# A change to a kernel

A Trainium2 kernel in raw Bass. Each change is traced through the code before it is run; then its result is given, and at the end why.

## The inputs

The reference program's inputs, by name, type and shape:

~~~text
x: float32 [8, 56, 128]
ctx_1024: float32 [8, 1500, 128]
g_xattn: float32 [2]
g_ffn: float32 [2]
L0_xattn_Wq: float32 [128, 128]
L0_xattn_bq: float32 [128]
L0_xattn_Wk: float32 [128, 128]
L0_xattn_bk: float32 [128]
L0_xattn_Wv: float32 [128, 128]
L0_xattn_bv: float32 [128]
L0_xattn_Wo: float32 [128, 128]
L0_xattn_bo: float32 [128]
L0_ffn_W1: float32 [512, 128]
L0_ffn_b1: float32 [512]
L0_ffn_W2: float32 [128, 512]
L0_ffn_b2: float32 [128]
L1_xattn_gamma_x: float32 [128]
L1_xattn_beta_x: float32 [128]
L1_xattn_gamma_l: float32 [128]
L1_xattn_beta_l: float32 [128]
L1_xattn_Wq: float32 [128, 512]
L1_xattn_Wkv: float32 [128, 1024]
L1_xattn_Wo: float32 [512, 128]
L1_ffn_weight: float32 [128, 128]
L1_ffn_bias: float32 [128]
~~~

## The kernel

This version passes the check below. Parts that the changes do not touch are left out, as marked.

~~~python
from contextlib import ExitStack
import numpy as np
import concourse.bass as bass
from concourse import mybir
F32 = mybir.dt.float32
F16 = mybir.dt.float16
ALU = mybir.AluOpType
ACT = mybir.ActivationFunctionType
AX = mybir.AxisListType
B, Q, S, D = 8, 56, 1500, 128
KP = 125
NC = S // KP
NB = 500
NJ = S // NB
CJ = NC // NJ
T = B * Q // 112
H0, G0 = 16, 4
GQ = (H0 // G0) * Q
H1, DH1 = 8, 64
NP1 = H1 // 2
HQ1 = H1 * Q
# ... lines 22 to 27 left out
SEG = 16
# ... lines 29 to 31 left out
START = [(0, w) for w in ("T0", "T1", "T2", "K0", "K1", "K2", "V0", "V1", "V2")] \
    + [(1, w) for w in ("T0", "T1", "T2")] \
    + [(1, "K0"), (0, "N0"), (1, "K1"), (0, "N1"), (1, "K2"), (0, "N2"), (0, "N3")]
# ... lines 35 to 46 stand in the diff
        self.first = isinstance(self.n, int) and self.n == 0
    def next(self, k=1):
        return Batch(self.i + (self.s + k) // self.w, (self.s + k) % self.w, self.w)
# ... lines 50 to 52 left out
def build(nc, x, ctx_in, g_xattn, g_ffn, w0q, b0q, w0k, b0k, w0v, b0v, w0o, b0o, f0w1, f0b1, f0w2,
          f0b2, gam_x, bet_x, gam_l, bet_l, w1q, w1kv, w1o, f1w, f1b, tables, cos_t, sin_t, out):
    with ExitStack() as ctx:
        def sb(name, shape, dt=F32):
            return ctx.enter_context(nc.sbuf_tensor(name, shape, dt))
        def sem(name):
            return ctx.enter_context(nc.semaphore(name))
        banks = ctx.enter_context(nc.psum_tensor("banks", [128, 8, 512], F32))
        misc = banks[:, 0, :]
        max_bank = [banks[:, 1, :], banks[:, 2, :]]
        acc = banks[:, 3, :]
        st_bank = [banks[:, 4:6, :], banks[:, 6:8, :]]
        ring = max_bank
        score4 = banks[:, 4:8, :]
        ident = sb("ident", [128, 128])
        ones = sb("ones", [128, 128])
# ... lines 69 to 77 left out
        nrm_t = sb("nrm_t", [128, B * Q])
        stats = sb("stats", [128, NC, 6])
        mv = sb("mv", [128, T, 2])
# ... lines 81 to 87 stand in the diff
        w2t = sb("w2t", [128, NF, D])
        w3t = sb("w3t", [128, D])
        sc3 = sb("sc3", [128, 4])
# ... lines 91 to 96 left out
        ctx_nat = [sb(f"ctx_nat{s}", [128, NC, D]) for s in range(2)]
        amax = sb("amax", [128, 8])
        arena = sb("arena", [128, ARENA])
        def carve(at, shape, dt=F32):
            n = int(np.prod(shape))
            words = n if dt == F32 else n // 2
            v = arena[:, at:at + words]
            if dt != F32:
                v = v.bitcast(dt)
            names = " ".join("abcd"[:len(shape)])
            if len(shape) > 1:
                v = v.rearrange(f"p ({names}) -> p {names}", **dict(zip("abcd", shape)))
            return v, at + words
        at = 0
        qs, at = carve(at, (G0, B, GQ), F16)
        q_hi, at = carve(at, (B, 4, Q), F16)
        q_lo, at = carve(at, (B, 4, Q), F16)
# ... lines 114 to 121 left out
        v, at = carve(at, (NC, D))
        raw_ctx = ctx_nat + [v]
        ctx_t, at = carve(at, (S,))
        k_hi, at = carve(at, (S,), F16)
        k_lo, at = carve(at, (S,), F16)
        for _ in range(3):
            v, at = carve(at, (2, 448))
            pt.append(v)
        max3, at = carve(at, (2 * G0, NJ))
        max1, at = carve(at, (2 * G0,))
        nmax, at = carve(at, (2 * G0, 4), F16)
        neg_diag = []
        for _ in range(2):
            v, at = carve(at, (4, 112), F16)
            neg_diag.append(v)
        sums, at = carve(at, (2 * GQ,))
        rsum0, at = carve(at, (GQ,))
        attn0, at = carve(at, (GQ,))
        qmask, at = carve(at, (B, Q))
        end_a = at
        at = 0
        xn = []
        for _ in range(2):
            v, at = carve(at, (NC, D))
            xn.append(v)
        x_hi, at = carve(at, (S,), F16)
        x_lo, at = carve(at, (S,), F16)
        kr0, at = carve(at, (NP1, SK))
        ux = []
        for _ in range(2):
            v, at = carve(at, (S,))
            ux.append(v)
        us = []
# ... lines 155 to 160 stand in the diff
        kr1, at = carve(at, (NP1, SK))
        prob = []
        for _ in range(2):
            v, at = carve(at, (SK,))
            prob.append(v)
        prob_t, at = carve(at, (NC + 1, HQ1))
        end_c = at
        atm, at = carve(max(late, end_a), (4, B, Q))
        hid, at = carve(at, (NF, B * Q))
        end_b = at
        kr = [kr0, kr1]
        at = max(end_c, end_b)
        pxa, at = carve(at, (H1, B, Q))
        q1, kl = (pxa[:, k:k + NP1].rearrange("p a b q -> p a (b q)") for k in (0, NP1))
        lat_nat = raw[:, 0:2, :].rearrange("p a b -> p (a b)").rearrange("p (b d) -> p b d", b=B)
        lat_s, qp = [], []
        for _ in range(2):
# ... lines 178 to 181 left out
        smax, at = carve(at, (8,))
        rsum1, at = carve(at, (2, NP1))
        rinv1, at = carve(at, (NP1,))
        rdiag = nrm_t[:].rearrange("p (a b) -> p a b", a=NP1)
        rb = tmp[:, 0:HQ1]
        var_c, at = carve(at, (6, NC))
        assert at <= ARENA
        x_in, w_in, row_in, tab_in = sem("x_in"), sem("w_in"), sem("row_in"), sem("tab_in")
        wb_in, wk_in, rope_in = sem("wb_in"), sem("wk_in"), sem("rope_in")
        ctx_a = [sem(f"ctx_a{s}") for s in range(WA)]
        ctx_c = [sem(f"ctx_c{s}") for s in range(2)]
# ... lines 193 to 196 left out
        gates_done = sem("gates_done")
        rstd_ready, rstd_ctx = sem("rstd_ready"), sem("rstd_ctx")
        vec = sem("vec")
        pe_part = sem("pe_part")
        qb_done = sem("qb_done")
        misc_full, misc_free = sem("misc_full"), sem("misc_free")
        khi_done = sem("khi_done")
        max_full, max_free = sem("max_full"), sem("max_free")
        max_comb, nmd_done, rows_full = sem("max_comb"), sem("nmd_done"), sem("rows_full")
        st_done, exp_done, pv_done = sem("st_done"), sem("exp_done"), sem("pv_done")
# ... lines 207 to 214 stand in the diff
        pvc_done, pxa_done = sem("pvc_done"), sem("pxa_done")
        rinv_done, diag_done = sem("rinv_done"), sem("diag_done")
        block = ctx.enter_context(nc.Block())
        x_tok = x.rearrange("(t u) q d -> (u q) t d", u=2)
        out_tok = out.rearrange("(t u) q d -> (u q) t d", u=2)
        ctx_dram = ctx_in.rearrange("b (p c) d -> b p c d", c=NC)
        def use_at(at, n, what):
# ... lines 222 to 235 stand in the diff
        PARTS = ["tok0", "q0", "gsum", "w1t", "w2t", "w3t", "proj0", "tok1", "hid0", "hid1", "hid2", "hid3",
                 "ffn0", "tok2", "q1_0", "q1_1", "q1_2", "q1_3", "kl_0", "kl_1", "kl_2", "kl_3",
                 "out0", "out1", "out2", "out3", "proj1", "tok3", "lin"]
        part = {name: k + 1 for k, name in enumerate(PARTS)}
# ... lines 240 to 243 left out
        def _(dve):
# ... lines 245 to 253 left out
            def norm_tokens(k, src, name=None):
# ... lines 255 to 257 left out
                for t in range(T):
                    ins = dve.bn_aggr(mv[0:112, t, :], stats[0:112, t, :])
# ... lines 260 to 262 left out
                for t in range(T):
                    ins = dve.tensor_scalar(nrm[:, t, :], src[:, t, :], mv[0:112, t, 0:1], rstd[0:112, t:t + 1],
                                            ALU.subtract, ALU.mult)
                step(ins, name)
            def residual(bank, bias, gate):
# ... lines 268 to 270 left out
                step(dve.scalar_tensor_tensor(out=tok[:], in0=t3, scalar=tg[0:112, gate:gate + 1], in1=tok[:],
                                              op0=ALU.mult, op1=ALU.add))
            def round_clip(v, factor, low, high, name=None):
                step(dve.tensor_scalar(v, v, factor, ROUND, ALU.mult, ALU.add))
# ... lines 275 to 281 stand in the diff
            step(dve.tensor_copy(nrm_t[:], max_bank[0][:, 0:448]), "nrm_t0")
            dve.wait_ge(w_in, 11 * SEG)
            dve.wait_ge(tab_in, SEG)
            dve.wait_ge(pe_part, part["q0"])
# ... lines 286 to 290 left out
            def k_lo_a(b, j):
                cols_j = slice(j * NB, (j + 1) * NB)
# ... lines 293 to 358 left out
            step(dve.tensor_scalar(sc3[:, 2:3], sc3[:, 1:2], 1.0 / 127.0, None, ALU.mult))
            step(dve.reciprocal(sc3[:, 3:4], sc3[:, 2:3]))
            round_clip(raw[:, 2, 0:D], sc3[:, 3:4], -128.0, 127.0)
# ... lines 362 to 368 stand in the diff
                dve.wait_ge(st_step, 4 * b.n + 1)
                sm, sd, sv, mean, va = (var_c[0:KP, k, :] for k in range(5))
                st = stats[0:KP]
                dve.tensor_tensor(sm, st[:, :, 1], st[:, :, 4], ALU.add)
# ... lines 373 to 401 stand in the diff
                    dve.wait_ge(add_done, NP1 * b.n + a - 1)
# ... lines 403 to 428 stand in the diff
            step(dve.tensor_copy(w2t[:].rearrange("p f d -> p (f d)"), max_bank[1]))
# ... lines 430 to 442 stand in the diff
            for j in range(NJ):
                rotate_c(first, 0, j)
            dve.wait_ge(pe_part, part["tok1"])
# ... lines 446 to 448 left out
            dve.wait_ge(pe_part, part["ffn0"])
# ... lines 450 to 462 left out
            for a in range(NP1):
                dve.wait_ge(pe_part, part[f"q1_{a}"])
                tick(dve.tensor_scalar(q1[:, a, :], hid_bank[a][:, 0:448], DH1 ** -0.5, None, ALU.mult), f"q1_{a}")
            for a in range(NP1):
# ... lines 467 to 500 stand in the diff
            dve.wait_ge(pe_part, part["proj1"])
            step(dve.scalar_tensor_tensor(out=tok[:], in0=banks[0:112, 0, :].rearrange("p (t d) -> p t d", t=T),
# ... lines 503 to 508 left out
            scale = amax[0:112, T:2 * T].unsqueeze(2).broadcast_to([112, T, D])
# ... lines 510 to 521 left out
        def _(sp):
# ... lines 523 to 529 left out
            first, second = Batch(0, 0), Batch(0, 1)
            sp.dma_start(tok[:], x_tok).then_inc(x_in, SEG)
            load_ctx_a(first)
            sp.dma_start(table[:], tables).then_inc(tab_in, SEG)
            for k, w in enumerate((w0q, w0k, w0v, w0o)):
                sp.dma_start(w0[:, k, :], w).then_inc(w_in, SEG)
            for k, v in enumerate((b0q, b0k, b0v)):
                sp.dma_start(cols[:, k:k + 1], v.rearrange("(p a) -> p a", a=1)).then_inc(w_in, SEG)
            for t in range(NF):
                sp.dma_start(cols[:, 3 + t:4 + t], f0b1[t * D:(t + 1) * D].rearrange("(p a) -> p a", a=1))\
                  .then_inc(w_in, SEG)
# ... lines 541 to 546 stand in the diff
                         f0w1.rearrange("(t p) d -> p t d", p=128)).then_inc(wb_in, SEG)
            sp.dma_start(raw[:, 1, :], f0w2).then_inc(wb_in, SEG)
            sp.dma_start(raw[:, 2, 0:D], f1w).then_inc(wb_in, SEG)
            sp.dma_start(w1q_sb[:], w1q).then_inc(wb_in, SEG)
            sp.dma_start(w1v_sb[:], w1kv[:, 512:1024]).then_inc(wb_in, SEG)
            sp.dma_start(w1o_sb[:], w1o.rearrange("(t p) d -> p t d", p=128)).then_inc(wb_in, SEG)
            sp.wait_ge(vec, at_vec["q_split"])
            for g in range(G0):
                for r, part in enumerate((q_hi, q_hi, q_lo)):
                    sp.dma_start(qs[32 * r:32 * r + 32, g, :, :],
                                 part[32 * g:32 * g + 32].rearrange("p b h q -> p b (h q)")).then_inc(qs_in, SEG)
            for b in (first, second):
                sp.wait_ge(misc_free, use_at(None, b.n, "K2") + 1)
                stack_keys(b)
                if b.first:
                    sp.dma_start(tmp[:], w1kv[:, 0:512]).then_inc(wk_in, SEG)
            with sp.Fori(0, (B - 2) // WA) as i:
                for s in range(WA):
# ... lines 565 to 571 stand in the diff
                      .then_inc(us_in[a % 2], SEG)
            sp.wait_ge(atm_done, B)
# ... lines 574 to 580 stand in the diff
            for s in range(2):
                sp.dma_start(lat_nat[KP - Q:KP].rearrange("p (t u) d -> p t u d", u=2)[:, :, s, :],
                             nrm[Q * s:Q * s + Q, :, :]).then_inc(lat_in, SEG)
# ... lines 584 to 593 left out
        def _(pool):
# ... lines 595 to 632 left out
            diagonals(batch_a_of(B - 1))
            def power_c(b):
# ... lines 635 to 652 stand in the diff
                q = q1[:, :, :].rearrange("p a (b q) -> p a b q", q=Q)
                k = kl[:, :, :].rearrange("p a (b q) -> p a b q", q=Q)
                pool.tensor_copy(qp[b.s][0:64, :, 0:Q], q[0:64, :, b.n, :]).then_inc(copies, 1)
                pool.wait_ge(copies, 4 * b.n + 1)
                pool.tensor_copy(qp[b.s][64:128, :, Q:2 * Q], q[64:128, :, b.n, :]).then_inc(copies, 1)
                pool.wait_ge(copies, 4 * b.n + 2)
                pool.tensor_copy(kr[b.s][:, :, S:SK], k[:, :, b.n, :]).then_inc(copies, 1)
# ... lines 660 to 695 stand in the diff
            def transpose_tokens(bank, k):
                pe.wait_ge(vec, at_vec[f"nrm{k}"])
                for t in range(T):
                    mm = pe.transpose(bank[:, t * 112:(t + 1) * 112], nrm[:, t, :], ident[0:112, 0:112])
# ... lines 700 to 812 left out
            for t in range(NF):
                mm = pe.transpose(max_bank[0][:, t * D:(t + 1) * D], raw[:, 0, t * D:(t + 1) * D], ident[:])
            mm.then_inc(pe_part, 1)
            for t in range(NF):
                mm = pe.transpose(max_bank[1][:, t * D:(t + 1) * D], raw[:, 1, t * D:(t + 1) * D], ident[:])
            mm.then_inc(pe_part, 1)
            pe.transpose(misc[:, 0:D], raw[:, 2, 0:D], ident[:])
            pe.matmul(misc[:, D:2 * D], ones[:], raw[:, 2, D:2 * D], start=True, stop=True).then_inc(pe_part, 1)
# ... lines 821 to 838 stand in the diff
                                       start=(n == 0), stop=(n == 2))
                mm.then_inc(ring_full, 1)
            pe.wait_ge(atm_done, B)
            for t in range(T):
                for h in range(4):
                    mm = pe.matmul(banks[0:112, 4, t * D:(t + 1) * D], atm[:, h, 2 * t:2 * t + 2, :].rearrange("p b q -> p (b q)"), w0[:, 3, :],
                                   start=(t == 0 and h == 0), stop=(h == 3), skip_group_check=True)
            mm.then_inc(pe_part, 1)
# ... lines 847 to 876 left out
            for a in range(NP1):
                pe.wait_ge(vec, at_vec[f"q1_{a}"])
                for n, (w, v) in enumerate(((wk_hi, 0), (wk_hi, 1), (wk_lo, 0))):
                    mm = pe.matmul(hid_bank[a][:, 0:448], w[:, a * D:(a + 1) * D], lat_split[v],
                                   start=(n == 0), stop=(n == 2))
                mm.then_inc(pe_part, 1)
            def scores_c(b, p):
                if p == 0:
                    pe.wait_ge(copies, 4 * (b.n + 1))
                pe.wait_ge(add_done, NP1 * b.n + p + 1)
                pe.wait_ge(exp1_done, NP1 * b.n + p)
                for k in range(4):
# ... lines 889 to 938 stand in the diff
                               pxa[:, h, :, :].rearrange("p b q -> p (b q)"), start=True, stop=True,
                               skip_group_check=True)
                if h % 2:
                    mm.then_inc(pe_part, 1)
            pe.wait_ge(vec, at_vec["out3"])
            for t in range(T):
                for a in range(NP1):
                    mm = pe.matmul(banks[0:112, 0, t * D:(t + 1) * D], hid[:, a, t * 112:(t + 1) * 112],
                                   w1o_sb[:, a, :], start=(t == 0 and a == 0), stop=(a == NP1 - 1),
                                   skip_group_check=True)
            mm.then_inc(pe_part, 1)
            transpose_tokens(banks[:, 1, :], 3).then_inc(pe_part, 1)
            pe.wait_ge(vec, at_vec["nrm_t3"])
            for t in range(T):
                mm = pe.matmul(banks[0:112, 2, t * D:(t + 1) * D], nrm_t[:, t * 112:(t + 1) * 112], w3t[:],
                               start=(t == 0), stop=True, skip_group_check=True)
# ... lines 955 to 961 stand in the diff
                act.wait_ge(misc_full, use + 1)
                if kind == "T":
                    act.activation(ctx_t[:, j * NB:(j + 1) * NB], misc[:, 0:NB], ACT.Copy).then_inc(misc_free, 1)
                elif kind == "K":
                    if j == 0 and not b.first:
                        act.wait_ge(ks_in[b.s - 1], 3 * G0 * SEG * (b.i + (1 if b.s else 0)))
                    act.activation(k_hi[:, j * NB:(j + 1) * NB], misc[:, 0:NB], ACT.Identity,
                                   bias=cols[:, 1:2]).then_inc(khi_done, 1)
# ... lines 970 to 984 left out
            def batch_a(b, left=2):
# ... lines 986 to 997 left out
                act.activation(sums, acc[:, 0:2 * GQ], ACT.Copy).then_inc(acc_free, 1)
            first, second = batch_a_of(0), batch_a_of(1)
# ... lines 1000 to 1002 left out
            with act.Fori(0, (B - 2) // WA) as i:
                for s in range(WA):
                    batch_a(Batch(i, s, WA))
# ... lines 1006 to 1022 stand in the diff
                       .then_inc(t_free, 1)
# ... lines 1024 to 1060 stand in the diff
        "L1_xattn_Wq", "L1_xattn_Wkv", "L1_xattn_Wo", "L1_ffn_weight", "L1_ffn_bias"]
def shape_constants():
    f = np.arange(128)
# ... lines 1064 to 1085 left out
~~~

## The check

Each version is built for the chip and then run in the instruction-level simulator with its race detector on. The run must end, and the outputs must be finite and agree with the reference within bounds. A version can fail by a data race, a semaphore race, a deadlock, NaN or inf, wrong values, a read of memory that it has not written, or a refusal by the build. The simulator fills memory that was never written with NaN and refuses most reads of bytes that still belong to an earlier tile.

## Change 1, to the kernel above

~~~diff
--- before.py
+++ after.py
@@ -35,12 +35,14 @@
 USES = [place[c] for c in range(NC) for place in (PRE, POST) if c in place]
 USES_LAST = [w for w in USES if w[0] in "VN"]
 PIECES = 2 * G0 * NJ
-SLOTS = [["S1", "T00", "X0", "T01", "X1", "T02", "X2", "T03", "K00"],
-         ["S2", "K01", "T10", "K02", "T11", "K10", "T12", "K11", "T13", "K12"],
-         ["S3", "T20", "K20", "T21", "K21", "T22", "K22", "T23", "K30"],
-         ["S0", "T30", "K31", "T31", "K32", "T32", "T33"]]
+EARLY = ["S1", "T00", "X0", "T01", "X1", "P0", "T02", "X2", "P1", "T03", "P2", "K00", "P3", "P4", "P5", "P6",
+         "S2", "T10", "K01", "T11", "P7", "K02", "P8", "P9", "T12", "K10", "T13", "P10", "K11", "P11", "P12", "R"]
+LATE = ["S3", "T20", "K12", "T21", "P0", "P1", "P2", "K20", "T22", "P3", "K21", "T23", "P4", "K22", "P5", "P6",
+        "S0", "T30", "K30", "T31", "P7", "P8", "K31", "T32", "P9", "K32", "T33", "P10", "P11", "P12", "R"]
 ARENA = 40900
-RING = 16
+RING = 15
+TURNS = 18
+HALF = H1 * Q // 2
 class Batch:
     def __init__(self, i, s, w=2):
         self.i, self.s, self.w, self.n = i, s, w, w * i + s
@@ -81,7 +83,7 @@
         var = sb("var", [128, 16])
         rstd = sb("rstd", [128, 16])
         w0 = sb("w0", [128, 4, D])
-        cols = sb("cols", [128, 8])
+        cols = sb("cols", [128, 9])
         rows = sb("rows", [128, 7, D])
         raw = sb("raw", [128, 3, 512])
         w1t = sb("w1t", [128, F])
@@ -155,6 +157,10 @@
         for _ in range(2):
             v, at = carve(at, (S,))
             us.append(v)
+        x_full = []
+        for _ in range(2):
+            v, at = carve(at, (NB,))
+            x_full.append(v)
         cos_sb, at = carve(at, (S,))
         sin_sb, at = carve(at, (S,))
         late = at
@@ -207,8 +213,8 @@
         acc_free, norm_step, atm_done = sem("acc_free"), sem("norm_step"), sem("atm_done")
         b_act = sem("b_act")
         xhat_done, gam_done, l2_done = sem("xhat_done"), sem("gam_done"), sem("l2_done")
-        st_step, xhi_done = sem("st_step"), sem("xhi_done")
-        ring_full, ring_free = sem("ring_full"), sem("ring_free")
+        st_step, xfull_done, xlo_done = sem("st_step"), sem("xfull_done"), sem("xlo_done")
+        ring_full, rot_done = sem("ring_full"), sem("rot_done")
         copies, add_done = sem("copies"), sem("add_done")
         s_done, smax_done, exp1_done = sem("s_done"), sem("smax_done"), sem("exp1_done")
         t_full, t_free = sem("t_full"), sem("t_free")
@@ -222,14 +228,17 @@
             if at is None:
                 return START.index((n, what))
             return len(START) + len(USES) * at.n + (USES_LAST if isinstance(at.n, int) else USES).index(what)
+        def ring_pos(what):
+            return int(what[1]) if what[0] == "X" else 3 + 3 * int(what[1]) + int(what[2])
         def ring_at(b, what):
-            k = {"X": lambda: int(what[1]), "K": lambda: 3 + 3 * int(what[1]) + int(what[2]),
-                 "R": lambda: 15 + RING}[what[0]]()
-            return k if b.first and what != "R" else RING * b.n - 1 + k
+            return RING * b.n + ring_pos(what)
         def ring_bank(b, what):
-            k = {"X": lambda: int(what[1]), "K": lambda: 3 + 3 * int(what[1]) + int(what[2]),
-                 "R": lambda: 15}[what[0]]()
-            return ring[k % 2] if b.first and what != "R" else ring[(k + 1) % 2]
+            return ring[(b.s + ring_pos(what)) % 2]
+        def turn_at(b, slots, what):
+            k = [w for w in slots if w[0] in "TR"].index(what)
+            if slots is EARLY:
+                return k if b.first else TURNS * b.n - 1 + k
+            return TURNS * b.n + 8 + k
         hid_bank = [banks[:, 6, :], banks[:, 7, :], banks[:, 0, :], banks[:, 3, :]]
         lat_split = [x_hi[:, 0:448], x_lo[:, 0:448]]
         heads_of = table[:, 0:4].unsqueeze(2).broadcast_to([128, 4, Q])
@@ -275,7 +284,9 @@
                 step(dve.tensor_scalar(v, v, ROUND, None, ALU.subtract))
                 step(dve.tensor_scalar(v, v, low, high, ALU.max, ALU.min), name)
             dve.memset(var[:], 1.0).then_inc(acc_free, 1)
+            dve.memset(amax[:], 0.0).then_inc(pxa_done, 2)
             dve.wait_ge(acc_free, 1)
+            dve.wait_ge(pxa_done, 2)
             dve.wait_ge(x_in, SEG)
             norm_tokens(0, tok, "nrm0")
             dve.wait_ge(pe_part, part["tok0"])
@@ -362,7 +373,7 @@
             step(dve.tensor_scalar(raw[:, 2, D:2 * D], ident[:], sc3[:, 2:3], None, ALU.mult), "wq")
             normalise_a(batch_a_of(B - 1))
             def stats_c(b):
-                dve.wait_ge(ctx_c[b.s], SEG * (b.i + 1))
+                dve.wait_ge(ctx_c[b.s], 2 * SEG * (b.i + 1))
                 for c in range(NC):
                     ins = dve.bn_stats(stats[0:KP, c, :], ctx_nat[b.s][0:KP, c, :])
                 ins.then_inc(st_step, 1)
@@ -373,29 +384,16 @@
                 dve.tensor_tensor(sd, st[:, :, 1], st[:, :, 4], ALU.subtract)
                 dve.tensor_tensor(sv, st[:, :, 2], st[:, :, 5], ALU.add).then_inc(st_step, 1)
                 dve.wait_ge(st_step, 4 * b.n + 2)
-                dve.tensor_scalar(mean, sm, 0.5, None, ALU.mult)
+                dve.tensor_scalar(mean, sm, -0.5, None, ALU.mult)
                 dve.tensor_tensor(sd, sd, sd, ALU.mult)
                 dve.tensor_scalar(sv, sv, 1.0 / D, EPS, ALU.mult, ALU.add).then_inc(st_step, 1)
                 dve.wait_ge(st_step, 4 * b.n + 3)
                 dve.scalar_tensor_tensor(out=va, in0=sd, scalar=0.25, in1=sv, op0=ALU.mult, op1=ALU.add)\
                    .then_inc(st_step, 1)
-            def xhat_c(b):
-                dve.wait_ge(rstd_ctx, b.n + 1)
-                for c in range(NC):
-                    v = ctx_nat[b.s][0:KP, c, :]
-                    ins = dve.tensor_scalar(v, v, var_c[0:KP, 3, c:c + 1], var_c[0:KP, 5, c:c + 1],
-                                            ALU.subtract, ALU.mult)
-                ins.then_inc(xhat_done, 1)
-            def beta_c(b):
-                dve.wait_ge(gam_done, b.n + 1)
-                dve.tensor_tensor(xn[b.s][0:KP], ctx_nat[b.s][0:KP],
-                                  rows[0:KP, 3, :].unsqueeze(1).broadcast_to([KP, NC, D]), ALU.add)\
-                   .then_inc(l2_done, 1)
             def x_lo_c(b, j):
                 cols_j = slice(j * NB, (j + 1) * NB)
-                dve.wait_ge(xhi_done, NJ * b.n + j + 1)
-                dve.tensor_tensor(x_lo[:, cols_j], ring_bank(b, f"X{j}")[:, 0:NB], x_hi[:, cols_j], ALU.subtract)\
-                   .then_inc(ring_free, 1)
+                dve.wait_ge(xfull_done, NJ * b.n + j + 1)
+                dve.tensor_tensor(x_lo[:, cols_j], x_full[j % 2], x_hi[:, cols_j], ALU.subtract).then_inc(xlo_done, 1)
             def rotate_c(b, a, j):
                 cols_j = slice(j * NB, (j + 1) * NB)
                 if j == 0 and not (b.first and a < 2):
@@ -403,26 +401,25 @@
                 dve.wait_ge(ring_full, ring_at(b, f"K{a}{j}") + 1)
                 bank = ring_bank(b, f"K{a}{j}")[:, 0:NB]
                 dve.tensor_tensor(kr[b.s][:, a, cols_j], bank, cos_sb[:, cols_j], ALU.mult)
-                dve.tensor_tensor(ux[a % 2][:, cols_j], bank, sin_sb[:, cols_j], ALU.mult).then_inc(ring_free, 1)
+                dve.tensor_tensor(ux[a % 2][:, cols_j], bank, sin_sb[:, cols_j], ALU.mult).then_inc(rot_done, 1)
             def max_c(b, p):
                 dve.wait_ge(s_done, NP1 * b.n + p + 1)
                 dve.tensor_reduce(smax[0:112, p:p + 1], score4[0:112, :, 0:SB], AX.XY, ALU.max, negate=True)\
                    .then_inc(smax_done, 1)
-            def diag_c(b):
-                dve.wait_ge(exp1_done, NP1 * (b.n + 1))
-                dve.reciprocal(rinv1[0:112, :], rsum1[0:112, b.s, :]).then_inc(rinv_done, 1)
-                dve.wait_ge(rinv_done, b.n + 1)
-                dve.tensor_tensor(rdiag[0:112], ident[0:112, 0:112].unsqueeze(1).broadcast_to([112, NP1, 112]),
-                                  rinv1[0:112, :].unsqueeze(2).broadcast_to([112, NP1, 112]), ALU.mult)\
+            def diag_c(b, h):
+                two = slice(2 * h, 2 * h + 2)
+                dve.wait_ge(exp1_done, NP1 * b.n + 2 * h + 2)
+                dve.reciprocal(rinv1[0:112, two], rsum1[0:112, b.s, two]).then_inc(rinv_done, 1)
+                dve.wait_ge(rinv_done, 2 * b.n + h + 1)
+                dve.tensor_tensor(rdiag[0:112, two], ident[0:112, 0:112].unsqueeze(1).broadcast_to([112, 2, 112]),
+                                  rinv1[0:112, two].unsqueeze(2).broadcast_to([112, 2, 112]), ALU.mult)\
                    .then_inc(diag_done, 1)
-            def finish_c(b, last=False):
-                r = ring_at(b, "R") - (RING - 1 if last else 0)
-                dve.wait_ge(ring_full, r + 1)
-                dve.tensor_copy(rb, ring[1 if last else 0][:, 0:HQ1]).then_inc(ring_free, 1)
-                dve.wait_ge(ring_free, r + 1)
-                dve.wait_ge(pvc_done, b.n + 1)
-                dve.tensor_tensor(pxa[:, :, b.n, :], acc[:, 0:HQ1].rearrange("p (h q) -> p h q", h=H1),
-                                  rb.rearrange("p (h q) -> p h q", h=H1), ALU.mult).then_inc(pxa_done, 1)
+            def finish_c(b, h, r):
+                part, heads = slice(h * HALF, (h + 1) * HALF), slice(4 * h, 4 * h + 4)
+                dve.wait_ge(t_free, r + 1)
+                dve.wait_ge(pvc_done, 2 * b.n + h + 1)
+                dve.tensor_tensor(pxa[:, heads, b.n, :], acc[:, part].rearrange("p (h q) -> p h q", h=4),
+                                  rb[:, part].rearrange("p (h q) -> p h q", h=4), ALU.mult).then_inc(pxa_done, 1)
             stats_c(first)
             dve.wait_ge(pe_part, part["w3t"])
             step(dve.tensor_copy(w1t[:], max_bank[0]))
@@ -430,13 +427,11 @@
             step(dve.tensor_copy(w3t[:], misc[:, 0:D]))
             step(dve.tensor_copy(ws_row[:], misc[:, D:2 * D]), "w_turned")
             step(dve.memset(lat_nat, 0.0))
-            xhat_c(first)
-            dve.wait_ge(row_in, 9 * SEG)
+            dve.wait_ge(row_in, 11 * SEG)
             dve.wait_ge(gates_done, 1)
             dve.wait_ge(pe_part, part["proj0"])
             residual(banks[:, 4, :], 0, 0)
             norm_tokens(1, tok, "nrm1")
-            beta_c(first)
             for j in range(NJ):
                 x_lo_c(first, j)
             dve.wait_ge(rope_in, 2 * SEG)
@@ -467,34 +462,47 @@
                 dve.wait_ge(pe_part, part[f"kl_{a}"])
                 tick(dve.tensor_copy(kl[:, a, :], hid_bank[a][:, 0:448]), f"kl_{a}")
             stats_c(second)
-            xhat_c(second)
             max_c(first, 0)
-            def batch_c(b, left=2):
+            def early_c(b, left=True):
                 n = b.next()
-                if left:
-                    beta_c(n)
-                for slot in SLOTS:
-                    p = int(slot[0][1])
-                    if p:
-                        max_c(b, p)
-                    elif left:
-                        max_c(n, 0)
-                    for what in slot:
-                        if what[0] == "X" and left:
-                            x_lo_c(n, int(what[1]))
-                        elif what[0] == "K" and left:
-                            rotate_c(n, int(what[1]), int(what[2]))
-                    if p == 2 and left == 2:
-                        stats_c(b.next(2))
-                    if p == 3 and left == 2:
-                        xhat_c(b.next(2))
-                diag_c(b)
-                finish_c(b, last=not left)
+                if not b.first:
+                    o = Batch(b.i - 1 + b.s, 1 - b.s)
+                    finish_c(o, 0, turn_at(o, LATE, "R"))
+                    diag_c(o, 1)
+                for what in EARLY:
+                    if what[0] == "S":
+                        max_c(b, int(what[1]))
+                    elif what[0] == "X" and left:
+                        x_lo_c(n, int(what[1]))
+                    elif what[0] == "K" and left:
+                        rotate_c(n, int(what[1]), int(what[2]))
+            def late_c(b, left=2):
+                n = b.next()
+                for what in LATE:
+                    if what == "S0":
+                        if left == 2:
+                            stats_c(n.next())
+                        if left:
+                            max_c(n, 0)
+                        diag_c(b, 0)
+                    elif what[0] == "S":
+                        max_c(b, int(what[1]))
+                    elif what[0] == "K" and left:
+                        rotate_c(n, int(what[1]), int(what[2]))
+            early_c(first)
             with dve.Fori(0, (B - 2) // 2) as i:
                 for s in range(2):
-                    batch_c(Batch(i, s))
-            batch_c(Batch(B // 2 - 1, 0), left=1)
-            batch_c(Batch(B // 2 - 1, 1), left=0)
+                    late_c(Batch(i, s))
+                    early_c(Batch(i, s).next())
+                    finish_c(Batch(i, s), 1, turn_at(Batch(i, s).next(), EARLY, "R"))
+            o, b = Batch(B // 2 - 1, 0), Batch(B // 2 - 1, 1)
+            late_c(o, left=1)
+            early_c(b, left=False)
+            finish_c(o, 1, turn_at(b, EARLY, "R"))
+            late_c(b, left=0)
+            finish_c(b, 0, turn_at(b, LATE, "R"))
+            diag_c(b, 1)
+            finish_c(b, 1, turn_at(b, LATE, "R") + 1)
             for a in range(NP1):
                 dve.wait_ge(pe_part, part[f"out{a}"])
                 tick(dve.tensor_copy(hid[:, a, :], score4[:, a, 0:448]), f"out{a}")
@@ -541,6 +549,8 @@
             load_ctx_a(second)
             for k, v in enumerate((b0o, f0b2, gam_x, bet_x, gam_l, bet_l, f1b)):
                 sp.dma_start(rows[:, k, :], v.partition_broadcast(128)).then_inc(row_in, SEG)
+            for k, v in enumerate((gam_x, bet_x)):
+                sp.dma_start(cols[:, 7 + k:8 + k], v.rearrange("(p a) -> p a", a=1)).then_inc(row_in, SEG)
             sp.dma_start(gates[:, 0:2], g_xattn.partition_broadcast(128)).then_inc(row_in, SEG)
             sp.dma_start(gates[:, 2:4], g_ffn.partition_broadcast(128)).then_inc(row_in, SEG)
             sp.dma_start(raw[:, 0, :].rearrange("p (t d) -> p t d", t=NF),
@@ -565,7 +575,7 @@
                     sp.wait_ge(misc_free, use_at(Batch(i, s, WA), None, "K2") + 1)
                     stack_keys(Batch(i, s, WA).next(2))
             def swap_halves(b, a):
-                sp.wait_ge(ring_free, ring_at(b, f"K{a}2") + 1)
+                sp.wait_ge(rot_done, NP1 * NJ * b.n + NJ * (a + 1))
                 for q in range(4):
                     p = q ^ 1
                     sp.dma_start(us[a % 2][32 * q:32 * q + 32, :], ux[a % 2][32 * p:32 * p + 32, :])\
@@ -574,7 +584,8 @@
             sp.dma_start(cos_sb, cos_t).then_inc(rope_in, SEG)
             sp.dma_start(sin_sb, sin_t).then_inc(rope_in, SEG)
             for b in (first, second):
-                sp.dma_start(ctx_nat[b.s][0:KP], ctx_dram[b.n]).then_inc(ctx_c[b.s], SEG)
+                for p in (slice(0, 112), slice(112, KP)):
+                    sp.dma_start(ctx_nat[b.s][p], ctx_dram[b.n][p]).then_inc(ctx_c[b.s], SEG)
             for a in range(NP1):
                 swap_halves(first, a)
             sp.wait_ge(vec, at_vec["nrm2"])
@@ -635,18 +646,26 @@
                 pool.wait_ge(st_step, 4 * (b.n + 1))
                 pool.tensor_tensor(var_c[0:KP, 5, :], var_c[0:KP, 4, :], neg_half[0:KP, 0:NC],
                                    ALU.pow).then_inc(rstd_ctx, 1)
+                pool.wait_ge(rstd_ctx, 2 * b.n + 1)
+                pool.tensor_tensor(var_c[0:KP, 2, :], var_c[0:KP, 3, :], var_c[0:KP, 5, :],
+                                   ALU.mult).then_inc(rstd_ctx, 1)
             def gamma_c(b):
                 pool.wait_ge(xhat_done, b.n + 1)
-                pool.tensor_tensor(ctx_nat[b.s][0:KP], ctx_nat[b.s][0:KP],
+                pool.tensor_tensor(xn[b.s][0:KP], ctx_nat[b.s][0:KP],
                                    rows[0:KP, 2, :].unsqueeze(1).broadcast_to([KP, NC, D]),
                                    ALU.mult).then_inc(gam_done, 1)
+            def beta_c(b):
+                pool.wait_ge(gam_done, b.n + 1)
+                pool.tensor_tensor(xn[b.s][0:KP], xn[b.s][0:KP],
+                                   rows[0:KP, 3, :].unsqueeze(1).broadcast_to([KP, NC, D]),
+                                   ALU.add).then_inc(l2_done, 1)
             def add_c(b, a):
                 pool.wait_ge(us_in[a % 2], 4 * SEG * (2 * b.n + a // 2 + 1))
                 pool.tensor_tensor(kr[b.s][:, a, 0:S], kr[b.s][:, a, 0:S], us[a % 2], ALU.add)\
                     .then_inc(add_done, 1)
             def copies_c(b):
                 if not b.first:
-                    pool.wait_ge(s_done, NP1 * (b.n - 1) + 2)
+                    pool.wait_ge(s_done, NP1 * b.n)
                 else:
                     pool.wait_ge(vec, at_vec["kl_3"])
                     pool.wait_ge(lat_in, 2 * SEG)
@@ -660,36 +679,40 @@
                 pool.wait_ge(copies, 4 * b.n + 3)
                 pool.tensor_copy(lat_s[b.s][0:KP, :], lat_nat[0:KP, b.n, :]).then_inc(copies, 1)
                 pool.wait_ge(copies, 4 * b.n + 4)
-            first = Batch(0, 0)
+            first, second = Batch(0, 0), Batch(0, 1)
             power_c(first)
+            pool.wait_ge(atm_done, B)
+            pool.wait_ge(row_in, 11 * SEG)
             gamma_c(first)
             powers(1, T)
             add_c(first, 0)
             add_c(first, 1)
             powers(2, T)
             powers(3, T)
-            add_c(first, 2)
-            add_c(first, 3)
-            power_c(Batch(0, 1))
-            gamma_c(Batch(0, 1))
             for s in range(2):
                 pool.memset(qp[s], 0.0).then_inc(pool_step, 1)
+            power_c(second)
             pool.wait_ge(pool_step, 3)
             copies_c(first)
-            def steady_c(b, last=False):
+            def early_c(b):
+                add_c(b, 2)
+                beta_c(b)
+                add_c(b, 3)
+            def late_c(b, last=False):
                 n = b.next()
+                add_c(n, 0)
                 copies_c(n)
-                add_c(n, 0)
+                if not last:
+                    power_c(n.next())
+                gamma_c(n)
                 add_c(n, 1)
-                if not last:
-                    power_c(b.next(2))
-                    gamma_c(b.next(2))
-                add_c(n, 2)
-                add_c(n, 3)
+            early_c(first)
             with pool.Fori(0, (B - 2) // 2) as i:
                 for s in range(2):
-                    steady_c(Batch(i, s))
-            steady_c(Batch(B // 2 - 1, 0), last=True)
+                    late_c(Batch(i, s))
+                    early_c(Batch(i, s).next())
+            late_c(Batch(B // 2 - 1, 0), last=True)
+            early_c(Batch(B // 2 - 1, 1))
             powers(4, T)
         @block.tensor
         def _(pe):
@@ -821,18 +844,23 @@
             def prep_c(b, what):
                 j = int(what[-1])
                 if what == "X0":
-                    pe.wait_ge(l2_done, b.n + 1)
-                if not (b.first and what in ("X0", "X1")):
-                    pe.wait_ge(ring_free, ring_at(b, what) - 1)
+                    pe.wait_ge(xhat_done, b.n + 1)
+                k = ring_pos(what)
+                if 2 <= k <= 4:
+                    pe.wait_ge(xfull_done, NJ * b.n + k - 1)
+                elif k > 4:
+                    pe.wait_ge(rot_done, NP1 * NJ * b.n + k - 4)
+                elif not b.first:
+                    pe.wait_ge(rot_done, NP1 * NJ * b.n + k - 1)
                 bank = ring_bank(b, what)
                 if what[0] == "X":
                     for r in range(CJ):
-                        mm = pe.transpose(bank[:, r * KP:(r + 1) * KP], xn[b.s][0:KP, CJ * j + r, :],
+                        mm = pe.transpose(bank[:, r * KP:(r + 1) * KP], ctx_nat[b.s][0:KP, CJ * j + r, :],
                                           ident[0:KP, 0:KP])
                 else:
                     a = int(what[1])
                     if a == 0:
-                        pe.wait_ge(ring_free, ring_at(b, f"X{j}") + 1)
+                        pe.wait_ge(xlo_done, NJ * b.n + j + 1)
                     cols_a = slice(a * D, (a + 1) * D)
                     for n, (w, v) in enumerate(((wk_hi, x_hi), (wk_hi, x_lo), (wk_lo, x_hi))):
                         mm = pe.matmul(bank[:, 0:NB], w[:, cols_a], v[:, j * NB:(j + 1) * NB],
@@ -889,50 +917,68 @@
                     mm = pe.matmul(score4[0:112, k, 0:SB], qp[b.s][:, p, :], kr[b.s][:, p, k * SB:(k + 1) * SB],
                                    start=True, stop=True)
                 mm.then_inc(s_done, 1)
-            def turn(b, p, q):
+            def turn(b, p, q, use):
                 if q == 0:
                     pe.wait_ge(exp1_done, NP1 * b.n + p + 1)
-                if p + q:
-                    pe.wait_ge(t_free, 16 * b.n + 4 * p + q)
+                if not (b.first and p + q == 0):
+                    pe.wait_ge(t_free, use)
                 for r in range(CJ if q < NJ else 1):
                     k = (CJ * q + r) * KP if q < NJ else SK - KP
                     mm = pe.transpose(misc[0:KP, r * 112:(r + 1) * 112], prob[p % 2][0:112, k:k + KP],
                                       ident[0:112, 0:112])
                 mm.then_inc(t_full, 1)
-            def finish_c(b, last=False):
-                pe.wait_ge(diag_done, b.n + 1)
-                r = ring_at(b, "R") - (RING - 1 if last else 0)
-                pe.wait_ge(ring_free, r - 1)
-                pe.matmul(ring[1 if last else 0][:, 0:HQ1], ones[0:112, :], rdiag[0:112].rearrange("p a b -> p (a b)"),
-                          start=True, stop=True).then_inc(ring_full, 1)
-                pe.wait_ge(t_free, 16 * (b.n + 1))
-                if last:
-                    pe.wait_ge(pxa_done, b.n)
-                for c in range(NC + 1):
-                    mm = pe.matmul(acc[:, 0:HQ1], xn[b.s][0:KP, c, :] if c < NC else lat_s[b.s][0:KP, :],
-                                   prob_t[0:KP, c, :], start=(c == 0), stop=(c == NC))
-                mm.then_inc(pvc_done, 1)
-            def batch_c(b, last=False):
-                for slot in SLOTS:
-                    for what in slot:
-                        if what == "S0":
-                            if not last:
-                                scores_c(b.next(), 0)
-                        elif what[0] == "S":
-                            scores_c(b, int(what[1]))
-                        elif what[0] == "T":
-                            turn(b, int(what[1]), int(what[2]))
-                        elif not last:
-                            prep_c(b.next(), what)
-                finish_c(b, last)
+            def sum_c(b, h, c, turned):
+                part = slice(h * HALF, (h + 1) * HALF)
+                if c == 0:
+                    pe.wait_ge(t_free, turned)
+                    pe.wait_ge(pxa_done, 2 * b.n + h + 2)
+                    if h == 0:
+                        pe.wait_ge(l2_done, b.n + 1)
+                mm = pe.matmul(acc[:, part], xn[b.s][0:KP, c, :] if c < NC else lat_s[b.s][0:KP, :],
+                               prob_t[0:KP, c, part], start=(c == 0), stop=(c == NC), skip_group_check=True)
+                if c == NC:
+                    mm.then_inc(pvc_done, 1)
+            def scale_c(b, h, use):
+                pe.wait_ge(diag_done, 2 * b.n + h + 1)
+                pe.wait_ge(t_free, use)
+                pe.matmul(misc[:, 0:HALF], ones[0:112, :],
+                          rdiag[0:112, 2 * h:2 * h + 2].rearrange("p a b -> p (a b)"),
+                          start=True, stop=True).then_inc(t_full, 1)
+            def half_c(b, slots, left=True):
+                o = Batch(b.i - 1 + b.s, 1 - b.s)
+                summed, h = (o, 1) if slots is EARLY else (b, 0)
+                turned = (turn_at(o, LATE, "T33") if h else turn_at(b, EARLY, "T13")) + 1
+                for what in slots:
+                    if what == "S0":
+                        if left:
+                            scores_c(b.next(), 0)
+                    elif what[0] == "S":
+                        scores_c(b, int(what[1]))
+                    elif what[0] == "T":
+                        turn(b, int(what[1]), int(what[2]), turn_at(b, slots, what))
+                    elif what[0] == "P":
+                        if not (h and b.first):
+                            sum_c(summed, h, int(what[1:]), turned)
+                    elif what[0] == "R":
+                        if not (h and b.first):
+                            scale_c(summed, h, turn_at(b, slots, what))
+                    elif left:
+                        prep_c(b.next(), what)
             pe.wait_ge(vec, at_vec["kl_3"])
             scores_c(first, 0)
+            half_c(first, EARLY)
             with pe.Fori(0, (B - 2) // 2) as i:
                 for s in range(2):
-                    batch_c(Batch(i, s))
-            batch_c(Batch(B // 2 - 1, 0))
-            batch_c(Batch(B // 2 - 1, 1), last=True)
-            pe.wait_ge(pxa_done, B)
+                    half_c(Batch(i, s), LATE)
+                    half_c(Batch(i, s).next(), EARLY)
+            half_c(Batch(B // 2 - 1, 0), LATE)
+            b = Batch(B // 2 - 1, 1)
+            half_c(b, EARLY, left=False)
+            half_c(b, LATE, left=False)
+            for c in range(NC + 1):
+                sum_c(b, 1, c, turn_at(b, LATE, "T33") + 1)
+            scale_c(b, 1, turn_at(b, LATE, "R") + 1)
+            pe.wait_ge(pxa_done, 2 * B + 2)
             for h in range(H1):
                 r = 64 * (h % 2)
                 mm = pe.matmul(score4[r:r + 64, h // 2, 0:448], w1v_sb[:, h * DH1:(h + 1) * DH1],
@@ -955,7 +1001,7 @@
             mm.then_inc(pe_part, 1)
         @block.scalar
         def _(act):
-            act.wait_ge(row_in, 9 * SEG)
+            act.wait_ge(row_in, 11 * SEG)
             act.activation(tg[:], gates[:], ACT.Tanh).then_inc(gates_done, 1)
             def job(b, what, use):
                 kind, j = what[0], int(what[1])
@@ -1006,17 +1052,30 @@
             batch_a(batch_a_of(B - 2), left=1)
             batch_a(batch_a_of(B - 1), left=0)
             first = Batch(0, 0)
-            def x_hi_c(b, j):
+            def xhat_c(b, chunks=range(NC)):
+                if chunks[0] == 0:
+                    act.wait_ge(rstd_ctx, 2 * b.n + 2)
+                for c in chunks:
+                    v = ctx_nat[b.s][0:KP, c, :]
+                    ins = act.activation(v, v, ACT.Identity, bias=var_c[0:KP, 2, c:c + 1],
+                                         scale=var_c[0:KP, 5, c:c + 1])
+                if chunks[-1] == NC - 1:
+                    ins.then_inc(xhat_done, 1)
+            def x_c(b, j):
                 act.wait_ge(ring_full, ring_at(b, f"X{j}") + 1)
-                act.activation(x_hi[:, j * NB:(j + 1) * NB], ring_bank(b, f"X{j}")[:, 0:NB], ACT.Copy)\
-                   .then_inc(xhi_done, 1)
+                if j == 2:
+                    act.wait_ge(xlo_done, NJ * b.n + 1)
+                bank = ring_bank(b, f"X{j}")[:, 0:NB]
+                act.activation(x_hi[:, j * NB:(j + 1) * NB], bank, ACT.Identity, scale=cols[:, 7:8], bias=cols[:, 8:9])
+                act.activation(x_full[j % 2], bank, ACT.Identity, scale=cols[:, 7:8], bias=cols[:, 8:9])\
+                   .then_inc(xfull_done, 1)
             def exp_c(b, p):
                 act.wait_ge(smax_done, NP1 * b.n + p + 1)
                 act.activation(prob[p % 2][0:112, :].rearrange("p (a b) -> p a b", a=4), score4[0:112, :, 0:SB],
                                ACT.Exp, bias=smax[0:112, p:p + 1],
                                accum_out=rsum1[0:112, b.s, p:p + 1]).then_inc(exp1_done, 1)
-            def turn(b, p, q):
-                act.wait_ge(t_full, 16 * b.n + 4 * p + q + 1)
+            def turn(b, p, q, use):
+                act.wait_ge(t_full, use + 1)
                 if q < NJ:
                     act.activation(prob_t[0:KP, CJ * q:CJ * (q + 1), p * 112:(p + 1) * 112],
                                    misc[0:KP, 0:448].rearrange("p (c k) -> p c k", c=CJ), ACT.Copy)\
@@ -1024,37 +1083,51 @@
                 else:
                     act.activation(prob_t[0:KP, NC, p * 112:(p + 1) * 112], misc[0:KP, 0:112], ACT.Copy)\
                        .then_inc(t_free, 1)
+            def scale_c(h, use):
+                act.wait_ge(t_full, use + 1)
+                act.activation(rb[:, h * HALF:(h + 1) * HALF], misc[:, 0:HALF], ACT.Copy).then_inc(t_free, 1)
+            xhat_c(first)
             for j in range(NJ):
-                x_hi_c(first, j)
+                x_c(first, j)
             for f in range(NF):
                 act.wait_ge(pe_part, part[f"hid{f}"])
                 act.activation(hid[:, f, :], hid_bank[f][:, 0:448], ACT.Relu,
                                bias=cols[:, 3 + f:4 + f]).then_inc(b_act, 1)
             exp_c(first, 0)
-            def batch_c(b, last=False):
-                for slot in SLOTS:
-                    turns = 0
-                    for what in slot:
-                        if what[0] == "T":
-                            if turns == 2:
-                                p = int(slot[0][1])
-                                if p:
-                                    exp_c(b, p)
-                                elif not last:
-                                    exp_c(b.next(), 0)
-                            turn(b, int(what[1]), int(what[2]))
-                            turns += 1
-                        elif what[0] == "X" and not last:
-                            x_hi_c(b.next(), int(what[1]))
+            xhat_c(Batch(0, 1))
             def load_c(b):
-                act.wait_ge(l2_done, b.n - 1)
-                act.dma_start(ctx_nat[b.s][0:KP], ctx_dram[b.n]).then_inc(ctx_c[b.s], SEG)
+                act.wait_ge(gam_done, b.n - 1)
+                for p in (slice(0, 112), slice(112, KP)):
+                    act.dma_start(ctx_nat[b.s][p], ctx_dram[b.n][p]).then_inc(ctx_c[b.s], SEG)
+            def half_c(b, slots, left=2):
+                h = 1 if slots is EARLY else 0
+                if left == 2 and not h:
+                    load_c(b.next(2))
+                for what in slots:
+                    if what[0] == "T":
+                        p, q = int(what[1]), int(what[2])
+                        if q == 2 and p < 3:
+                            exp_c(b, p + 1)
+                        elif q == 2 and left:
+                            exp_c(b.next(), 0)
+                        turn(b, p, q, turn_at(b, slots, what))
+                    elif what[0] == "R":
+                        if left == 2 and not h:
+                            xhat_c(b.next(2))
+                        if not (h and b.first):
+                            scale_c(h, turn_at(b, slots, what))
+                    elif what[0] == "X" and left:
+                        x_c(b.next(), int(what[1]))
+            half_c(Batch(0, 0), EARLY)
             with act.Fori(0, (B - 2) // 2) as i:
                 for s in range(2):
-                    load_c(Batch(i, s).next(2))
-                    batch_c(Batch(i, s))
-            batch_c(Batch(B // 2 - 1, 0))
-            batch_c(Batch(B // 2 - 1, 1), last=True)
+                    half_c(Batch(i, s), LATE)
+                    half_c(Batch(i, s).next(), EARLY)
+            half_c(Batch(B // 2 - 1, 0), LATE, left=1)
+            b = Batch(B // 2 - 1, 1)
+            half_c(b, EARLY, left=0)
+            half_c(b, LATE, left=0)
+            scale_c(1, turn_at(b, LATE, "R") + 1)
 _INS = ["x", "ctx_1024", "g_xattn", "g_ffn", "L0_xattn_Wq", "L0_xattn_bq", "L0_xattn_Wk", "L0_xattn_bk",
         "L0_xattn_Wv", "L0_xattn_bv", "L0_xattn_Wo", "L0_xattn_bo", "L0_ffn_W1", "L0_ffn_b1", "L0_ffn_W2",
         "L0_ffn_b2", "L1_xattn_gamma_x", "L1_xattn_beta_x", "L1_xattn_gamma_l", "L1_xattn_beta_l",
~~~

### Trace

1. Inventory, in diff order.
 - SLOTS becomes EARLY/LATE; RING 15, TURNS 18, HALF 224.
 - `cols` widens to 9; the arena gains `x_full`, 2×500 words.
 - Semaphores `xfull_done`, `xlo_done`, `rot_done` replace `xhi_done`, `ring_free`. New index functions are `ring_pos` and `turn_at`.
 - DVE: `pxa_done` is preset to 2, the mean is negated, `diag_c`/`finish_c` run by halves, and xhat and beta leave.
 - SP: gamma/beta columns (`row_in` 11), split context loads, swaps on `rot_done`.
 - Pool: a bias product, gamma into `xn`, beta, reordered adds and copies.
 - PE: `X` transposes `ctx_nat`; half sums go to `acc`; scales go through `misc`.
 - ACT: xhat, `x_c`, scale copies, loads.

2. Space. xn 3072 + x_hi/x_lo 1500 + kr0 6224 + ux/us 6000 + x_full 1000 + cos/sin 3000 gives late = 20796 words (SK = 1556). kr1, prob and prob_t (6224 + 3112 + 5824) give end_c = 35956. pxa adds 3584; lat_s and qp, read as [128] and [4,112] fp32 (their carve lines are left out), add 1152; 92 remain: 40784 words, 163,136 bytes against 163,600. If end_a sets end_b, end_b is unchanged. It fits on that reading.

3. Ring. `ring_bank` is (s + pos) % 2, and 15 positions per batch are odd, so banks alternate across batches. Batch 1 X0 (position 0) reuses the bank of batch 0 K31: wait 12·1−1 = 11, and K31 is rotation 11. X1 waits 12. X2 waits `xfull_done` 3n+1, K01 (position 4) 3n+3, K02 12n+1. Each value names the reader two positions back.

4. Turns. Batch 0 EARLY takes 0..7 (R is skipped). Batch 0 LATE takes 8..16, batch 1 EARLY 17..25, batch 1 LATE 26..34, batch 2 EARLY starts at 18·2−1 = 35. PE waits `t_free >= use`, ACT waits `t_full >= use + 1`. The tail uses R+1 on PE, ACT and DVE alike. `misc` has one owner at a time.

5. Does PE write one half of `acc` while DVE reads the other half of the bank? `sum_c` waits `pxa_done >= 2n+h+2`. With the preset 2, half 0 of batch 1 needs 4 (both halves of batch 0 finished); half 1 needs 5, after `finish_c(1,0)`. So the reads and the writes never overlap. The Trainium skill's PSUM page says a `first_mm` clears bits over the whole bank; the other half has been summed and read by then. Final wait 2B+2 = 18 = 2+16.

6. Do those waits close a cycle? `finish_c(b-1,1)` follows `early_c(b)` on DVE and needs PE's EARLY R of b, which needs `diag_c(b-1,1)`, placed at the start of `early_c(b)`. LATE R of b needs `diag_c(b,0)`, which follows `max_c(n,0)` at S0. PE issues that S0 before R. No cycle here.

7. Pool order. `add_c(n,0)` needs rotations K00–K02 from EARLY. `copies_c(n)` waits `s_done >= 4n`, which S3 at the head of LATE gives. `power_c(n.next())` needs `stats_c` at S0, ahead of DVE's K30, whose wait 4n+2 needs `add_c(n,1)`. `early_c` then releases `add_done` 4b+3 and 4b+4, which K00 and K10 of the next batch wait for. The chain advances.

8. WAR on `lat_s`, `qp` and `xn`: the previous user of the slot is batch n−2, whose half 1 is summed in EARLY of n−1. PE issues S3 of n−1 after P12, so `s_done` 4n covers it; the TensorE page states that matmuls complete in program order. `gamma_c` follows that same wait.

9. `var_c[2]` now carries −mean·rstd and is also `sv`. Can `stats_c(b+3)` overwrite it under `xhat_c(b+2)`? ACT runs that xhat at LATE R of b, before `exp_c(b+1,1)`. DVE's `max_c(b+1,2)` needs S2, which waits for that exp, and DVE reaches the later stats only after it. Ordered. The sign is right: Identity(scale·v + bias) with mean = −0.5·sm. `power_c` waits on its own `rstd_ctx` between the two operations.

10. Context reload: `load_c(b+2)` waits `gam_done >= b+1`, so gamma of b has read the slot, and gamma waited for xhat. PE's X reads ended before ACT's `x_c` of that batch, earlier on ACT. Two DMAs give 32 per load, matching `2 * SEG * (b.i + 1)`. The load for the same semaphore's next turn comes after that count was consumed.

11. `x_full`: j = 2 waits `xlo_done` 3n+1. The next batch's j = 0 follows K02, which waited for 3n+3. `x_c` rewrites x_hi only after the next X transposes, which PE issues behind K32. `cols[:,7:9]` is filled under `row_in` 11, waited by ACT at its start: 7+2+2 = 11.

12. `prob_t`: T00 of b+1 follows P12 of b's half 0 on PE, and T20 follows EARLY's half-1 sums. `prob[0]` is rewritten by `exp_c(b,2)` after turn T03. `rb` and `rdiag` halves are rewritten only after `finish_c` for that half, through a later `diag_done`. pxa overlays q1/kl, yet only index b.n is written, after `copies_c(b)`.

13. A removed wait: first X0 formerly waited `l2_done`, which DVE raised after copying `max_bank` into w1t and w2t. Now it waits `xhat_done`, which comes from `stats_c(first)`, ahead of those copies on DVE. Ring banks are `max_bank`, and X0 and X1 of the first batch have no other wait. Could PE overwrite bank 1 under `dve.tensor_copy(w1t[:], max_bank[0])`? The calls `prep_c(first, ...)` stand in left-out lines. The step named `"w_turned"`, placed just after these copies, exists to be waited for, and w1t's and w3t's PE uses lie behind later `vec` names. A wait on it ahead of the preps is plausible but not printed; this stays open.

14. First batch elsewhere: Pool waits `atm_done` B before writing xn; PE waits the same before proj0, so x_hi and x_full are written after phase A. Loop ends: loads reach batch 7 (b = 5), `late_c(6)` skips power, and batch 7 preps nothing. `Batch(i,1).next()` is (i+1,0) and its predecessor (i,1).

15. Weighing. Counts, banks and orders close on the printed lines. The riskiest new access is first X0 into `max_bank`, which rests on an unseen wait. Failing that, a data race would come first. In the steady state the riskiest is the half-bank `acc`, closed by `pe.wait_ge(pxa_done, 2 * b.n + h + 2)`. The forecast is a pass, with the remaining doubt on a data race.

Verdict before the run: it passes the check (chance of passing: 66 in 100).

### Result

The version passed the check.

## Why change 1 passed

A near version failed with a data race:

~~~text
PsumBankConflict: PSUM bank conflict (core 0): PE WRITE(banks) and the earlier DVE READ(banks) both use PSUM bank 3, partitions 0-31, and nothing orders them: the earlier instruction is DVE instruction #564 and engine PE is only synchronized with DVE instructions through #563.
Prior Instruction I-1245 : DVE TensorTensor out=[dt.float32@arena_set:R[DVE_tmp_1252][[40900, 128], [448, 4], [1, 56]]] in=[dt.float32@banks_set+1536:[[4096, 128], [1, 224]], dt.float32@tmp_set:[[512, 128], [1, 224]]] op=AluOpType.mult  update:S[pxa_done]++1
[cut]
~~~

From that version to this one:

~~~diff
--- before.py
+++ after.py
@@ -932,5 +932,5 @@
                 if c == 0:
                     pe.wait_ge(t_free, turned)
-                    pe.wait_ge(pxa_done, 2 * b.n + h + 1)
+                    pe.wait_ge(pxa_done, 2 * b.n + h + 2)
                     if h == 0:
                         pe.wait_ge(l2_done, b.n + 1)
~~~

The easiest place to break is `acc`, one PSUM bank now split into halves: PE sums one half while DVE may still read the other in `finish_c`. Finishes run in the order (0,0), (0,1), (1,0), so 2n+h of them precede the sum of half h of batch n. `dve.memset(amax[:], 0.0).then_inc(pxa_done, 2)` adds 2, so `pe.wait_ge(pxa_done, 2 * b.n + h + 2)` demands every earlier finish.

The near version waited for `2 * b.n + h + 1`, one finish short. For half 1 it asked 2n+2, met by the preset and 2n finishes, while `finish_c(b, 0)` is number 2n+1. The message shows that read: a DVE `mult` at `banks_set+1536`, 224 wide, which is columns 0 to 223 of bank 3, half 0, raising `pxa_done`. PE was synchronized only through DVE #563, and the read is #564. The PE instruction is not named; likely it is `sum_c` of half 1 starting at `P0`.

The halves use different columns, so no byte is shared. The deciding rule is in the message and on the PSUM page of the Trainium skill: one bank and 32-partition quadrant must not be accessed by two engines at once, disjoint columns included.

On a chip. No chip run of this version is shown, and a pass in the simulator leaves that open.

The trace in hindsight. Step 5 decided it: it put the PE write and the DVE read on the one bank, and its values recount (batch 1: 4 and 5; final 18 = 2 + 16). Step 6 rightly found no cycle through the finishes.



Step 7's wait inside `rotate_c` ("whose wait 4n+2") is printed with the kernel: `dve.wait_ge(add_done, NP1 * b.n + a - 1)` with a = 3. Step 2 read the carves of `lat_s` and `qp` without their lines. Step 13 guessed an unprinted wait before the first `prep_c`; the pass settles for the simulator that X0 meets no unordered `max_bank` copy, though which line orders it stays unseen.

To carry over. When an accumulator in one PSUM bank is split by columns into halves that different engines write and read, count the semaphore wait so that the write of one half follows the read of the other half too, any preset included.
